# A change to a kernel

A Trainium2 kernel in raw Bass. Each change is traced through the code before it is run; then its result is given, and at the end why.

## The inputs

From the reference program:

~~~python
kernel_name = 'mk_gnn_ffn_d2_gnn_r16_4999b5'
~~~

The reference program's inputs, by name, type and shape:

~~~text
x: float32 [3125, 256]
src: int32 [100000]
dst: int32 [100000]
edge_attr_128: float32 [100000, 128]
L0_gnn_Wn: float32 [256, 256]
L0_gnn_bn: float32 [256]
L0_gnn_We: float32 [256, 128]
L0_gnn_be: float32 [256]
L0_gnn_attn: float32 [1, 1, 256]
L0_ffn_Wr: float32 [256, 8]
L0_ffn_W1s: float32 [256, 1024]
L0_ffn_b1s: float32 [1024]
L0_ffn_W2s: float32 [1024, 256]
L0_ffn_b2s: float32 [256]
L0_ffn_W1p: float32 [8, 256, 1024]
L0_ffn_b1p: float32 [8, 1024]
L0_ffn_W2p: float32 [8, 1024, 256]
L0_ffn_b2p: float32 [8, 256]
L1_gnn_W1: float32 [256, 1024]
L1_gnn_att_src1: float32 [4, 256]
L1_gnn_att_dst1: float32 [4, 256]
L1_gnn_b1: float32 [1024]
L1_gnn_gn_w: float32 [1024]
L1_gnn_gn_b: float32 [1024]
L1_gnn_gn_ms: float32 [1024]
L1_gnn_W2: float32 [1024, 256]
L1_gnn_att_src2: float32 [1, 256]
L1_gnn_att_dst2: float32 [1, 256]
L1_gnn_b2: float32 [256]
L1_ffn_router_w: float32 [8, 256]
L1_ffn_w1: float32 [8, 256, 256]
L1_ffn_b1: float32 [8, 256]
L1_ffn_w2: float32 [8, 256, 256]
L1_ffn_b2: float32 [8, 256]
~~~

## The kernel

This version passes the check below. Parts that the changes do not touch are left out, as marked.

~~~python
from contextlib import ExitStack
import concourse.bass as bass
from concourse import mybir
F32 = mybir.dt.float32
BF16 = mybir.dt.bfloat16
F16 = mybir.dt.float16
I32 = mybir.dt.int32
ALU = mybir.AluOpType
ACT = mybir.ActivationFunctionType
AX_X = mybir.AxisListType.X
P = 128
BIG = 1.0e30
N_NODES = 3125
D = 256
KD = D // P
NT = -(-N_NODES // P)
N_LAST = N_NODES - (NT - 1) * P
UNROLL = 5
# ... lines 19 to 21 left out
ER = -(-N_EDGES // EW)
CH = ER * EC
# ... lines 24 to 31 left out
def linked(eng, sem, start=0):
# ... lines 33 to 45 left out
    def sem(self, name):
        s = self.nc.alloc_semaphore(f"{self.tag}_{name}")
        self.sems.append(s)
        return s
def at(i, n=1):
    return bass.ds(i, n)
def wait_alone(eng, sem, value):
    eng.wait_ge(sem, value)
    eng.nop(nofuse=True)
def strides(eng, n, step):
    return eng.Fori(0, n - step + 1, step)
def strides_from(eng, start, end, step):
    return eng.Fori(start, end - step + 1, step)
def every_lane(row, n):
    return row.rearrange("(o n) -> o n", o=1).to_broadcast([P, n])
# ... lines 61 to 64 left out
        block = ctx.enter_context(nc.Block())
        @block.vector
        def _(dve):
            nc.vector.memset(X[:, NT - 1, :], 0.0).then_inc(zeroed, 1)
        @block.sync
        def _(sp):
            full = (NT - 1) * P
            sp.dma_start(X[:, 0:NT - 1, :], x[0:full, :].rearrange("(t p) d -> p t d", p=P)).then_inc(loaded, 16)
            sp.wait_ge(zeroed, 1)
            sp.dma_start(X[0:N_LAST, NT - 1, :], x[full:N_NODES, :]).then_inc(loaded, 16)
            sp.wait_ge(loaded, 32)
        @block.gpsimd
        def _(pool):
            link = linked(pool, pool_step)
            link(nc.gpsimd.memset(ident[:, :], 0.0))
            link(nc.gpsimd.affine_select(out=ident[:, :], in_=ident[:, :], compare_op=ALU.not_equal, fill=1.0,
                                         base=0, pattern=[[-1, P]], channel_multiplier=1))
            link(nc.gpsimd.tensor_copy(ident16[:, :], ident[:, :]))
            link(nc.gpsimd.iota(iota_p[:, :], pattern=[[0, 1]], base=0, channel_multiplier=1,
                                allow_small_or_imprecise_dtypes=True))
def project_nodes(nc, sems, tag, X, ident, weights, width, finish, xT_all=None):
    with ExitStack() as ctx:
        k = Names(nc, ctx, sems, tag)
        stats = k.sb("stats", [P, NT, 6])
        mv = k.sb("mv", [P, NT, 2])
        var = k.sb("var", [P, NT])
        std = k.sb("std", [P, NT])
        rstd = k.sb("rstd", [P, NT])
        xn = k.sb("xn", [P, UNROLL, D])
        xT = k.sb("xT", [P, UNROLL, D])
        banks = -(-width // 512)
        turned = [k.ps(f"turned{b}", [P, 512]) for b in range(2)]
        prod = [k.ps(f"prod{b}", [P, banks * 512]) for b in range(2)]
        s_stats, s_aggr, s_var = k.sem("s_stats"), k.sem("s_aggr"), k.sem("s_var")
# ... lines 99 to 105 stand in the diff
            with strides(dve, NT, UNROLL) as i:
                for u in range(UNROLL):
                    nc.vector.bn_stats(stats[:, at(i + u), :], X[:, at(i + u), :]).then_inc(s_stats, 1)
            dve.wait_ge(s_stats, NT)
            for t in range(NT):
                nc.vector.bn_aggr(mv[:, t, :], stats[:, t, :]).then_inc(s_aggr, 1)
            dve.wait_ge(s_aggr, NT)
            nc.vector.tensor_scalar(var[:, :], mv[:, :, 1], 1e-5, None, ALU.add).then_inc(s_var, 1)
# ... lines 114 to 131 stand in the diff
            nc.scalar.activation(std[:, :], var[:, :], ACT.Sqrt).then_inc(s_std, 1)
            act.sem_inc(xT_ready, 2)
            with strides(act, NT, UNROLL) as i:
                for u in range(UNROLL):
                    act.wait_ge(turned_ready, i + (u + 1 + UNROLL))
                    act.wait_ge(prod_ready, i + (u + 1))
                    last = nc.scalar.activation(xT[:, u, :], turned[u % 2][:, 0:D], ACT.Copy)
                    if xT_all is not None:
                        last = nc.scalar.activation(xT_all[:, :, bass.ds((i + u) * P, P)],
                                                    turned[u % 2][:, 0:D].rearrange("p (k n) -> p k n", k=KD),
                                                    ACT.Copy)
                    last.then_inc(xT_ready, 1)
        @block.tensor
        def _(pe):
            pe.sem_inc(turned_ready, UNROLL)
            pe.sem_inc(prod_ready, UNROLL)
            def turn(i, u):
                pe.wait_ge(xn_ready, i + (u + 1))
                pe.wait_ge(xT_ready, i + max(u + 1, 2))
                for c in range(KD):
                    last = nc.tensor.transpose(turned[u % 2][:, c * P:(c + 1) * P],
                                               xn[:, u, c * P:(c + 1) * P], ident[:, :])
# ... lines 154 to 160 stand in the diff
                        last = nc.tensor.matmul(prod[u % 2][:, n:n + m], xT[:, u, c * P:(c + 1) * P],
                                                weights(c)[:, n:n + m], start=(c == 0), stop=(c == KD - 1))
                last.then_inc(prod_ready, 1)
            with strides(pe, NT, UNROLL) as i:
                for u in range(UNROLL):
                    turn(i, u)
                    if u > 0:
                        project(i, u - 1)
                project(i, UNROLL - 1)
def edge_constants(nc, sems, g, src, dst, dpad, srclo):
    with ExitStack() as ctx:
        k = Names(nc, ctx, sems, "edge")
        src_i = k.sb("src_i", [ER, EW], I32)
        dst_i = k.sb("dst_i", [ER, EW], I32)
        lo_i = k.sb("lo_i", [ER, EW], I32)
        hi_i = k.sb("hi_i", [ER, EW], I32)
        dst_f = k.sb("dst_f", [ER, EW])
        lo_f = k.sb("lo_f", [ER, EW])
        hi_f = k.sb("hi_f", [ER, EW])
        lo_h = k.sb("lo_h", [ER, EW], F16)
        key_f = k.sb("key_f", [ER, EW])
# ... lines 182 to 192 left out
        ready, turned_ready, copied = k.sem("ready"), k.sem("turned_ready"), k.sem("copied")
        below_ready, count_ready, stored = k.sem("below_ready"), k.sem("count_ready"), k.sem("stored")
        ends_ready, pool_step, tab_ready = k.sem("ends_ready"), k.sem("pool_step"), k.sem("tab_ready")
        block = ctx.enter_context(nc.Block())
# ... lines 197 to 232 left out
        def _(dve):
# ... lines 234 to 243 left out
            link(nc.vector.scalar_tensor_tensor(out=key_f[:, :], in0=hi_f[:, :], scalar=float(KEY),
                                                in1=dst_f[:, :], op0=ALU.mult, op1=ALU.add))
# ... lines 246 to 258 left out
            for out, other in ((g.start_bias, prev), (g.end_bias, nxt)):
                link(nc.vector.tensor_tensor(out[:, :], dst_f[:, :], other[:, :], ALU.not_equal))
                link(nc.vector.tensor_scalar(out[:, :], out[:, :], -BIG, None, ALU.mult))
        turns = [(g.hi, hi_f), (g.lo, lo_f), (g.key, key_f)]
        @block.tensor
        def _(pe):
            pe.wait_ge(ready, 1)
            for n, (_, row) in enumerate(turns):
                for t in range(EC):
                    m = n * EC + t
                    if m >= 2:
                        pe.wait_ge(copied, m - 1)
                    nc.tensor.transpose(turned[m % 2][:, 0:ER], row[:, t * P:(t + 1) * P],
                                        g.ident[0:ER, 0:ER]).then_inc(turned_ready, 1)
            pe.wait_ge(below_ready, 1)
            nc.tensor.matmul(count[:, 0:NB], ones[:, :], below[:, :], start=True, stop=True).then_inc(count_ready, 1)
        @block.scalar
        def _(act):
            for n, (lane, _) in enumerate(turns):
                for t in range(EC):
                    m = n * EC + t
                    act.wait_ge(turned_ready, m + 1)
                    nc.scalar.activation(lane[:, t:CH:EC], turned[m % 2][:, 0:ER], ACT.Copy).then_inc(copied, 1)
def gnn0_project(nc, sems, g, X, a):
    with ExitStack() as ctx:
# ... lines 284 to 293 left out
        with ExitStack() as inner:
# ... lines 295 to 298 left out
            turned_ready, copied = ki.sem("turned_ready"), ki.sem("copied")
            block = inner.enter_context(nc.Block())
            @block.sync
            def _(sp):
                sp.dma_start(wn[:, :, :], a["L0_gnn_Wn"].rearrange("(k p) c -> p k c", p=P)).then_inc(loaded, 16)
                sp.dma_start(we[:, :, :], a["L0_gnn_We"].rearrange("(k p) c -> p k c", p=P)).then_inc(loaded, 16)
                sp.dma_start(attn[:, :], a["L0_gnn_attn"].rearrange("a b (k p) -> p (a b k)", p=P), allow_slow_non_contiguous=True).then_inc(loaded, 16)
                sp.dma_start(bn[:, :], a["L0_gnn_bn"].rearrange("(k p) -> p k", p=P), allow_slow_non_contiguous=True).then_inc(loaded, 16)
                sp.dma_start(be[:, :], a["L0_gnn_be"].rearrange("(k p) -> p k", p=P), allow_slow_non_contiguous=True).then_inc(loaded, 16)
                sp.dma_start(bn_row[:, :], every_lane(a["L0_gnn_bn"], D)).then_inc(loaded, 16)
            @block.vector
            def _(dve):
                dve.wait_ge(loaded, 96)
                nc.vector.tensor_tensor(bias[:, :], bn[:, :], be[:, :], ALU.add)
                for c in range(KD):
                    nc.vector.tensor_scalar(attn_wide[:, c, :], g.ones[:, :], attn[:, c:c + 1], None,
                                            ALU.mult).then_inc(bias_ready, 1)
                nc.vector.memset(g.H[:, :, D:D + 1], 1.0)
                dve.wait_ge(turned_ready, 1)
                for c in range(KD):
                    nc.vector.tensor_copy(wT[:, c, 0:D], turned[c][:, 0:D])
                    nc.vector.tensor_copy(wT[:, c, D:D + 1], small[:, c:c + 1])
                nc.vector.tensor_copy(g.const[:, :], small[:, 4:5])
                nc.vector.tensor_copy(g.v[:, :], small[:, P:2 * P])
# ... lines 323 to 341 left out
        def finish(i, psum, xn):
            nc.vector.tensor_tensor(g.H[:, at(i), 0:D], psum[:, 0:D], bn_row[:, :], ALU.add)
            return nc.vector.tensor_copy(g.HS[:, at(i)], psum[:, D:D + 1])
        project_nodes(nc, sems, "ln0", X, g.ident, lambda c: wT[:, c, :], D + 1, finish)
AT_ONCE = 16
ROWS_AT_ONCE = 2
LOOK = ROWS_AT_ONCE * EC
def edge_softmax(nc, sems, g, a):
    full = N_EDGES // P
    tail = N_EDGES - full * P
    rounds = full // AT_ONCE
    rest = full - rounds * AT_ONCE
    attr = a["edge_attr_128"]
    with ExitStack() as ctx:
        k = Names(nc, ctx, sems, "soft")
        raw = k.sb("raw", [P, 2, AT_ONCE, P])
        scaled = k.sb("scaled", [P, 2, AT_ONCE, P])
        ea = k.sb("ea", [P, CH])
# ... lines 360 to 371 left out
        scaled_ready, ea_ready, pads_clear = k.sem("scaled_ready"), k.sem("ea_ready"), k.sem("pads_clear")
# ... lines 373 to 375 left out
        score_ready, turned_ready, copied = k.sem("score_ready"), k.sem("turned_ready"), k.sem("copied")
# ... lines 377 to 389 left out
        block = ctx.enter_context(nc.Block())
        @block.sync
        def _(sp):
            with strides(sp, rounds, 2) as r:
                for u in range(2):
                    sp.wait_ge(scaled_ready, r + (u + 1))
                    rows = attr[bass.ds((r + u) * (AT_ONCE * P), AT_ONCE * P), :].rearrange("(c p) d -> p c d", p=P)
                    for half in (slice(0, P // 2), slice(P // 2, P)):
                        sp.dma_start(raw[half, u, :, :], rows[half, :, :]).then_inc(attr_in[u], 16)
            sp.wait_ge(scaled_ready, rounds + 1)
            sp.dma_start(raw[:, 0, 0:rest, :],
                         attr[rounds * AT_ONCE * P:full * P, :].rearrange("(c p) d -> p c d", p=P)).then_inc(attr_in[0], 16)
            sp.wait_ge(pads_clear, 1)
            sp.dma_start(raw[0:tail, 0, rest, :], attr[full * P:N_EDGES, :]).then_inc(attr_in[0], 16)
        @block.gpsimd
        def _(pool):
            pool.sem_inc(scaled_ready, 2)
            def scale(u, n):
                return nc.gpsimd.tensor_tensor(scaled[:, u, :, :], raw[:, u, :, :],
                                               g.v[:, :].rearrange("p (o d) -> p o d", o=1).to_broadcast([P, n, P]),
                                               ALU.mult)
            with strides(pool, rounds, 2) as r:
                for u in range(2):
                    pool.wait_ge(attr_in[u], r * 16 + 32)
                    pool.wait_ge(ea_ready, r + (u + 1))
                    scale(u, AT_ONCE).then_inc(scaled_ready, 1)
            pool.wait_ge(scaled_ready, rounds + 1)
            nc.gpsimd.memset(raw[:, 0, rest:AT_ONCE, :], 0.0).then_inc(pads_clear, 1)
            pool.wait_ge(pads_clear, 1)
            pool.wait_ge(attr_in[0], rounds * 16 + 32)
            pool.wait_ge(ea_ready, rounds + 1)
            scale(0, AT_ONCE).then_inc(scaled_ready, 1)
        @block.scalar
        def _(act):
            with strides(act, ER // ROWS_AT_ONCE, 2) as r:
                for u in range(2):
                    act.wait_ge(pick_ready, r + (u + 1))
                    act.dma_start(lo_rows[:, u, :],
                                  every_lane(g.srclo[bass.ds((r + u) * (LOOK * P), LOOK * P)], LOOK * P)
# ... lines 429 to 440 left out
        def _(pe):
            with strides(pe, ER // ROWS_AT_ONCE, 2) as r:
# ... lines 443 to 473 left out
        def _(dve):
            link = linked(dve, step)
            link(nc.vector.tensor_copy(parts[:, 0, :], g.HS[:, :]))
            link(nc.vector.tensor_tensor(left[:, :], g.HS[:, :], parts[:, 0, :], ALU.subtract))
            link(nc.vector.tensor_copy(parts[:, 1, :], left[:, :]))
            link(nc.vector.tensor_tensor(left[:, :], left[:, :], parts[:, 1, :], ALU.subtract))
            link(nc.vector.tensor_copy(parts[:, 2, :], left[:, :]))
            dve.sem_inc(pick_ready, 2)
            dve.sem_inc(found_ready, 2)
            dve.sem_inc(ea_ready, 2)
            def look_up(r, u):
                dve.wait_ge(lo_in[u], r * 8 + 16)
                dve.wait_ge(found_ready, r + (u + 1))
                nc.vector.tensor_scalar(pick_lo[:, u, :], lo_rows[:, u, :], g.iota_p[:, 0:1], None,
                                        ALU.is_equal).then_inc(pick_ready, 1)
            def select(r, u):
                chunks = bass.ds((r + u) * LOOK, LOOK)
                nc.vector.tensor_tensor(pick_hi[:, u, :, :],
                                        g.hi[:, chunks].rearrange("p (c o) -> p c o", o=1).to_broadcast([P, LOOK, NT]),
                                        g.iota_hi[:, :].rearrange("p (o h) -> p o h", o=1).to_broadcast([P, LOOK, NT]),
                                        ALU.is_equal).then_inc(sel_step, 1)
                dve.wait_ge(sums_ready, r + (u + 1))
                dve.wait_ge(sel_step, (r + u) * 2 + 1)
                nc.vector.tensor_tensor(picked[:, u, :, :], pick_hi[:, u, :, :],
                                        sums[u][:, 0:LOOK * NT].rearrange("p (c h) -> p c h", h=NT),
# ... lines 499 to 514 stand in the diff
            link(nc.vector.scalar_tensor_tensor(out=ea[:, :], in0=found[:, :], scalar=g.const[:, 0:1], in1=ea[:, :],
                                                op0=ALU.add, op1=ALU.add))
            nc.vector.scalar_tensor_tensor(out=score[:, :], in0=ea[:, :], scalar=0.01, in1=ea[:, :],
                                           op0=ALU.mult, op1=ALU.max).then_inc(score_ready, 1)
            dve.wait_ge(copied, EC)
            def carry_over(way, bias, values, edge, scan):
                link(nc.vector.tensor_reduce(ends[:, 0:1], bias[:, :], AX_X, ALU.min))
                nc.vector.tensor_copy(ends[:, 1:2], values[:, edge:edge + 1]).then_inc(ends_ready, 1)
                dve.wait_ge(line_ready, way + 1)
                link(nc.vector.tensor_copy(lines[:, :], line[:, 0:2 * ER]))
                link(nc.vector.memset(carry[:, :], -BIG))
                scan().then_inc(carry_line, 1)
                dve.wait_ge(col_ready, way + 1)
                link(nc.vector.tensor_copy(carry_in[:, :], col[0:ER, 0:1]))
            link(nc.vector.tensor_tensor_scan(run[:, :], g.start_bias[:, :], score_r[:, :], -BIG, ALU.add, ALU.max))
            carry_over(0, g.start_bias, run, EW - 1,
                       lambda: nc.vector.tensor_tensor_scan(carry[:, 1:ER + 1], lines[:, 0:ER], lines[:, ER:2 * ER],
                                                            -BIG, ALU.add, ALU.max))
            link(nc.vector.tensor_tensor_scan(run[:, :], g.start_bias[:, :], score_r[:, :], carry_in[:, 0:1],
                                              ALU.add, ALU.max))
            link(nc.vector.tensor_tensor_scan(top[:, ::-1], g.end_bias[:, ::-1], run[:, ::-1], -BIG, ALU.add, ALU.max))
# ... lines 536 to 540 left out
            nc.vector.tensor_tensor(top[:, :], score_r[:, :], top[:, :], ALU.subtract).then_inc(diff_ready, 1)
            dve.wait_ge(prob_ready, 1)
            for n in range(3):
                link(nc.vector.tensor_copy(part_h[:, :], prob[:, :]))
                nc.vector.tensor_copy(part[n][:, :], part_h[:, :]).then_inc(split_ready, 1)
                link(nc.vector.tensor_tensor(prob[:, :], prob[:, :], part_h[:, :], ALU.subtract))
RING = 16
WEIGHTED_BY_DVE = 0
def edge_matrices(nc, sems, g, X):
    with ExitStack() as ctx:
# ... lines 551 to 569 left out
        block = ctx.enter_context(nc.Block())
# ... lines 571 to 583 left out
        def _(dve):
            link = linked(dve, step)
            nc.vector.memset(zeros[:, :], 0.0).then_inc(zeroed, 1)
            def hot(b, c, item):
# ... lines 588 to 591 left out
                for n in range(WEIGHTED_BY_DVE):
                    nc.vector.tensor_scalar(lane[:, at(slot), n + 1, :], g.iota_lo[:, :], g.lo[:, at(c)],
                                            g.PT[:, at(c), n], ALU.is_equal, ALU.mult)
# ... lines 595 to 600 left out
            for t in range(NT):
                nc.vector.tensor_scalar(new[:, t % 2, :], agg[:, t + 1, 0:D], rden[:, t:t + 1], 0.0,
                                        ALU.mult, ALU.max).then_inc(new_step, 1)
# ... lines 604 to 606 left out
        def _(pool):
            nc.gpsimd.memset(AT[:, :, :], 0.0).then_inc(AT_clear, 1)
            nc.gpsimd.memset(no_rows[:, :], 0.0).then_inc(AT_clear, 1)
            n = 3 - WEIGHTED_BY_DVE
            def weigh(b, c, item):
                slot = item % RING
                wait_alone(pool, hot_ready, item + 1)
                nc.gpsimd.tensor_tensor(lane[:, at(slot), 4 - n:4, :].rearrange("p o n l -> p (o n) l"),
                                        lane[:, at(slot), 0, :].to_broadcast([P, n, P]),
                                        g.PT[:, at(c), 3 - n:3].rearrange("p o n -> p (o n)").rearrange(
                                            "p (n o) -> p n o", o=1).to_broadcast([P, n, P]),
                                        ALU.mult).then_inc(weighted_ready, 1)
            all_items(pool, weigh)
        @block.tensor
        def _(pe):
            pe.wait_ge(zeroed, 1)
            pe.wait_ge(AT_clear, 2)
            pe.sem_inc(item_done, RING)
# ... lines 625 to 659 left out
        def _(act):
            act.sem_inc(drained, 2)
            act.sem_inc(agg_kept, 1)
            def keep(i):
                nc.scalar.activation(agg[:, at(i), :], abank[0][:, 0:D + 1], ACT.Copy).then_inc(agg_kept, 1)
            with act.Fori(0, NT) as i:
                act.wait_ge(stored, i * 16 + 16)
                for s in range(SUB):
# ... lines 668 to 671 left out
                    mine = bass.ds(s * DB, DB)
# ... lines 673 to 680 left out
        def _(sp):
            sp.wait_ge(AT_clear, 2)
            for q in range(0, SLOT_TILES, GROUP):
                sp.dma_start(g.slot_rows[q * P:(q + GROUP) * P, :].rearrange("(t p) d -> p t d", p=P),
                             no_rows[:, :].rearrange("p (o d) -> p o d", o=1).to_broadcast([P, GROUP, D])
                             ).then_inc(cleared, 16)
            sp.wait_ge(cleared, SLOT_TILES // GROUP * 16)
            sp.sem_inc(stored, 32)
# ... lines 689 to 696 left out
def gnn1_tables(nc, sems, g, X, a):
    with ExitStack() as ctx:
        k = Names(nc, ctx, sems, "tab1")
        wa = k.sb("wa", [P, KD, 2 * H1])
        with ExitStack() as inner:
            ki = Names(nc, inner, sems, "prep1")
            att = [ki.sb(f"att{n}", [P, H1, D]) for n in range(2)]
            prod = ki.sb("prod", [P, H1, D])
# ... lines 705 to 709 left out
            def _(sp):
                sp.dma_start(g.W1[:, :, :], a["L1_gnn_W1"].rearrange("(k p) n -> p k n", p=P)).then_inc(loaded, 16)
                for n, name in enumerate(("L1_gnn_att_src1", "L1_gnn_att_dst1")):
                    sp.dma_start(att[n][:, :, :].rearrange("p h c -> p (h c)"),
                                 every_lane(a[name].rearrange("h c -> (h c)"), H1 * D)).then_inc(loaded, 16)
                sp.dma_start(b1rows[:, :], a["L1_gnn_b1"].rearrange("(j p) -> j p", p=P)).then_inc(loaded, 16)
            @block.vector
            def _(dve):
                link = linked(dve, step)
                dve.wait_ge(loaded, 64)
                for n in range(2):
                    for c in range(KD):
                        link(nc.vector.tensor_tensor(prod[:, :, :], att[n][:, :, :],
                                                     g.W1[:, c, :].rearrange("p (h c) -> p h c", h=H1), ALU.mult))
                        link(nc.vector.tensor_reduce(wa[:, c, n * H1:(n + 1) * H1], prod[:, :, :], AX_X, ALU.add))
# ... lines 725 to 730 left out
            def _(pe):
                pe.wait_ge(loaded, 64)
                nc.tensor.transpose(turned[:, 0:H1 * KD], b1rows[:, :],
                                    g.ident[0:H1 * KD, 0:H1 * KD]).then_inc(turned_ready, 1)
        def finish(i, psum, xn):
            nc.vector.tensor_copy(g.XN[:, at(i), 0:D], xn)
            return nc.vector.tensor_copy(g.AL[:, at(i), :], psum[:, 0:2 * H1])
        project_nodes(nc, sems, "ln1", X, g.ident, lambda c: wa[:, c, :], 2 * H1, finish)
# ... lines 739 to 744 left out
        turned_ready, copied, stored = k.sem("turned_ready"), k.sem("copied"), k.sem("stored")
        block = ctx.enter_context(nc.Block())
        @block.tensor
        def _(pe):
            for j in range(n):
                if j >= 2:
                    pe.wait_ge(copied, j - 1)
                nc.tensor.transpose(turned[j % 2][:, 0:P], table[:, :, j], g.ident[:, :]).then_inc(turned_ready, 1)
        @block.scalar
        def _(act):
            for j in range(n):
                act.wait_ge(turned_ready, j + 1)
                nc.scalar.activation(row[:, j, :], turned[j % 2][:, 0:P], ACT.Copy).then_inc(copied, 1)
        @block.sync
        def _(sp):
            for j in range(n):
                sp.wait_ge(copied, j + 1)
                sp.dma_start(dram[j].rearrange("(t p) -> t p", p=P), row[:, j, :]).then_inc(stored, 16)
            sp.wait_ge(stored, n * 16)
def gat_heads(nc, sems, g):
    UN = H1
    with ExitStack() as ctx:
# ... lines 767 to 789 left out
        block = ctx.enter_context(nc.Block())
# ... lines 791 to 799 left out
        def _(sp):
            sp.dma_start(als[:, :, :].rearrange("p h n -> p (h n)"),
                         every_lane(g.al_rows[0:H1, :].rearrange("h n -> (h n)"), H1 * NT * P)).then_inc(rows_in, 16)
            def load(i):
                sp.dma_start(C[:, parity(i), :].rearrange("p o n -> p (o n)"),
                             g.ct[at(i), :, :].rearrange("o p n -> p (o n)")).then_inc(c_in, 16)
                sp.dma_start(ar[:, parity(i), :, :].rearrange("p o h d -> p (o h) d"),
                             g.al_rows[H1:2 * H1, bass.ds(i * P, P)].rearrange("(o h) d -> o h d", o=1)
                             .to_broadcast([P, H1, P])).then_inc(c_in, 16)
# ... lines 809 to 825 left out
        def _(pool):
            def body(i, first=False, last=False):
                for h in range(H1):
                    n = i * UN + h
                    if not (first and h < 2):
                        wait_alone(pool, A_ready, n - 1)
                    if h == 0:
                        wait_alone(pool, c_in, i * 32 + 32)
                    nc.gpsimd.tensor_tensor(
                        work[h % 2][:, :].rearrange("p (t d) -> p t d", d=P),
                        g.AL[:, :, h:h + 1].to_broadcast([P, NT, P]),
                        ar[:, parity(i), h, :].to_broadcast([P, NT, P]), ALU.add).then_inc(u_ready, 1)
            tiles(pool, body)
# ... lines 839 to 958 left out
        def _(dve):
            def self_loops(i):
                dve.wait_ge(c_in, i * 32 + 32)
                mine = C[:, parity(i), bass.ds(i * P, P)].rearrange("p o n -> p (o n)")
                nc.vector.tensor_tensor(mine, mine, g.ident[:, :], ALU.add).then_inc(loops_in, 1)
            def top(i, h):
# ... lines 965 to 968 left out
                nc.vector.tensor_tensor_reduce(out=absent[:, :], in0=als[:, h, :], in1=absT[:, 0:NT * P], scale=1.0,
                                               scalar=-3.0e38, op0=ALU.subtract, op1=ALU.max,
                                               accum_out=mx[:, h:h + 1]).then_inc(step, 1)
            def tops(i):
# ... lines 973 to 977 left out
                nc.vector.scalar_tensor_tensor(out=m[:, :], in0=m[:, :], scalar=SLOPE1, in1=m[:, :],
                                               op0=ALU.mult, op1=ALU.max).then_inc(step, 1)
                dve.wait_ge(step, i * per + H1 + 2)
                for h in range(H1):
                    last = nc.vector.tensor_scalar(m_diag[:, h, :], g.ident[:, :], m[:, h:h + 1], None, ALU.mult)
                last.then_inc(tops_ready, 1)
            def less_max(i, h):
                dve.wait_ge(u_ready, i * UN + h + 1)
                nc.vector.scalar_tensor_tensor(out=work[h % 2][:, :], in0=work[h % 2][:, :], scalar=SLOPE1,
                                               in1=work[h % 2][:, :], op0=ALU.mult, op1=ALU.max).then_inc(v_ready, 1)
# ... lines 988 to 991 left out
                nc.vector.tensor_tensor(w3, w3, mrow[:, h * P:(h + 1) * P].rearrange("p (o d) -> p o d", o=1)
                                        .to_broadcast([P, NT, P]), ALU.subtract).then_inc(w_ready, 1)
            def weigh(i, h, early):
# ... lines 995 to 998 left out
                nc.vector.scalar_tensor_tensor(out=A[h % 2][:, :, :].rearrange("p t d -> p (t d)"),
                                               in0=work[h % 2][:, :], scalar=1.0,
                                               in1=C[:, parity(i), :].rearrange("p o n -> p (o n)"),
                                               op0=ALU.min, op1=ALU.mult).then_inc(A_ready, 1)
# ... lines 1003 to 1040 left out
def normalise_hidden(nc, sems, g, a):
    J = H1 * KD
    with ExitStack() as ctx:
# ... lines 1044 to 1049 left out
        prod = k.sb("prod", [P, J, D])
# ... lines 1051 to 1058 left out
        nT = [k.sb(f"nT{b}", [P, J, P]) for b in range(UNROLL)]
# ... lines 1060 to 1064 left out
        block = ctx.enter_context(nc.Block())
        @block.sync
        def _(sp):
            for n, name in enumerate(("L1_gnn_gn_w", "L1_gnn_gn_b", "L1_gnn_gn_ms")):
                sp.dma_start(par_rows[n * J:(n + 1) * J, :], a[name].rearrange("(j p) -> j p", p=P)).then_inc(loaded, 16)
            sp.dma_start(w2[:, :, 0:D], a["L1_gnn_W2"].rearrange("(j p) n -> p j n", p=P)).then_inc(loaded, 16)
            for n, name in enumerate(("L1_gnn_att_src2", "L1_gnn_att_dst2")):
                sp.dma_start(att[n][:, :], every_lane(a[name].rearrange("h c -> (h c)"), D)).then_inc(loaded, 16)
            with strides(sp, NT, UNROLL) as i:
                for u in range(UNROLL):
                    sp.dma_start(hT[:, at(i + u), :, :].rearrange("p o j d -> p (o j d)"),
                                 g.h1[at(i + u), :, :].rearrange("o p n -> p (o n)")).then_inc(h_in, 16)
        @block.vector
        def _(dve):
            link = linked(dve, step)
            dve.wait_ge(loaded, 96)
            for n in range(2):
                link(nc.vector.tensor_tensor(prod[:, :, :], w2[:, :, 0:D],
                                             att[n][:, :].rearrange("p (o c) -> p o c", o=1).to_broadcast([P, J, D]),
                                             ALU.mult))
                link(nc.vector.tensor_reduce(w2[:, :, D + n:D + n + 1], prod[:, :, :], AX_X, ALU.add))
# ... lines 1086 to 1091 left out
            link(nc.vector.tensor_scalar(mean[:, :], mean[:, :], 1.0 / N_NODES, None, ALU.mult))
            link(nc.vector.tensor_tensor(shift[:, :], mean[:, :], par[:, 2, :], ALU.mult))
            nc.vector.tensor_scalar(shift[:, :], shift[:, :], -1.0, None, ALU.mult).then_inc(shift_ready, 1)
# ... lines 1095 to 1097 left out
            nc.vector.tensor_scalar(var[:, :], var[:, :], 1.0 / N_NODES, 1e-5, ALU.mult, ALU.add).then_inc(var_ready, 1)
            dve.wait_ge(std_ready, 1)
            link(nc.vector.reciprocal(scale[:, :], std[:, :]))
            link(nc.vector.tensor_tensor(scale[:, :], scale[:, :], par[:, 0, :], ALU.mult))
            link(nc.vector.tensor_tensor(bias[:, :], scale[:, :], shift[:, :], ALU.mult))
            nc.vector.tensor_tensor(bias[:, :], bias[:, :], par[:, 1, :], ALU.add).then_inc(scale_ready, 1)
            dve.sem_inc(p_taken, 2)
            with strides(dve, NT, UNROLL) as i:
                for u in range(UNROLL):
                    dve.wait_ge(p_ready, i + (u + 1 + UNROLL))
# ... lines 1108 to 1110 left out
        def _(act):
# ... lines 1112 to 1125 left out
            with strides(act, NT, UNROLL) as i:
                for u in range(UNROLL):
# ... lines 1128 to 1133 left out
        def _(pe):
            pe.wait_ge(loaded, 96)
            nc.tensor.transpose(turned[:, 0:3 * J], par_rows[:, :], g.ident[0:3 * J, 0:3 * J]).then_inc(turned_ready, 1)
            pe.sem_inc(p_ready, UNROLL)
            with strides(pe, NT, UNROLL) as i:
                for u in range(UNROLL):
                    pe.wait_ge(n_ready, i + (u + 1))
                    pe.wait_ge(p_taken, i + max(u + 1, 2))
                    for j in range(J):
                        last = nc.tensor.matmul(prod_bank[u % 2][:, 0:D + 2], nT[u][:, j, :], w2[:, j, :],
                                                start=(j == 0), stop=(j == J - 1))
                    last.then_inc(p_ready, 1)
    rows_of(nc, sems, "rows2", g, g.AL, 2, g.al_rows)
CBUF = 4
def gat_single(nc, sems, g, X, a):
    with ExitStack() as ctx:
# ... lines 1150 to 1169 left out
        block = ctx.enter_context(nc.Block())
        PAIR = 2
        def tiles(eng, body):
            for i in range(3):
                body(i, i % 2)
            with strides_from(eng, 3, NT - 4, PAIR) as i:
# ... lines 1176 to 1184 left out
        def _(sp):
            sp.dma_start(als[:, :], every_lane(g.al_rows[0], NT * P)).then_inc(rows_in, 16)
            sp.dma_start(b2row[:, :], every_lane(a["L1_gnn_b2"], D)).then_inc(rows_in, 16)
            def load(i):
                sp.dma_start(C[:, slot(i), :].rearrange("p o n -> p (o n)"),
                             g.ct[at(i), :, :].rearrange("o p n -> p (o n)")).then_inc(c_in, 16)
                sp.dma_start(ar[:, slot(i), :].rearrange("p o d -> p (o d)"),
                             every_lane(g.al_rows[1, bass.ds(i * P, P)], P)).then_inc(c_in, 16)
# ... lines 1193 to 1206 left out
        def _(pool):
            def body(i, b):
                if not (isinstance(i, int) and i < 2):
                    wait_alone(pool, A_ready, i - 1)
                wait_alone(pool, c_in, i * 32 + 32)
                nc.gpsimd.tensor_tensor(work[b][:, :].rearrange("p (t d) -> p t d", d=P),
                                        g.AL[:, :, 0:1].to_broadcast([P, NT, P]),
                                        ar[:, slot(i), :].to_broadcast([P, NT, P]), ALU.add).then_inc(u_ready, 1)
            tiles(pool, body)
# ... lines 1216 to 1261 left out
        def _(dve):
            PER = 3
            def self_loops(i):
                dve.wait_ge(c_in, i * 32 + 32)
                mine = C[:, slot(i), bass.ds(i * P, P)].rearrange("p o n -> p (o n)")
                nc.vector.tensor_tensor(mine, mine, g.ident[:, :], ALU.add).then_inc(loops_in, 1)
            def top(i):
# ... lines 1269 to 1271 left out
                nc.vector.tensor_tensor_reduce(out=junk[:, :], in0=als[:, :], in1=absT[:, 0:NT * P], scale=1.0,
                                               scalar=-3.0e38, op0=ALU.subtract, op1=ALU.max,
# ... lines 1274 to 1277 left out
                nc.vector.scalar_tensor_tensor(out=m[:, :], in0=m[:, :], scalar=SLOPE1, in1=m[:, :],
                                               op0=ALU.mult, op1=ALU.max).then_inc(step, 1)
                dve.wait_ge(step, i * PER + 3)
                nc.vector.tensor_scalar(m_diag[:, :], g.ident[:, :], m[:, 0:1], None, ALU.mult).then_inc(tops_ready, 1)
            def less_max(i, b):
                dve.wait_ge(u_ready, i + 1)
                nc.vector.scalar_tensor_tensor(out=work[b][:, :], in0=work[b][:, :], scalar=SLOPE1,
                                               in1=work[b][:, :], op0=ALU.mult, op1=ALU.max).then_inc(v_ready, 1)
# ... lines 1286 to 1288 left out
                nc.vector.tensor_tensor(w3, w3, mrow[:, 0:P].rearrange("p (o d) -> p o d", o=1)
                                        .to_broadcast([P, NT, P]), ALU.subtract).then_inc(w_ready, 1)
            def weigh(i, b):
# ... lines 1292 to 1294 left out
                nc.vector.scalar_tensor_tensor(out=A[b][:, :, :].rearrange("p t d -> p (t d)"),
                                               in0=work[b][:, :], scalar=1.0,
                                               in1=C[:, slot(i), :].rearrange("p o n -> p (o n)"),
                                               op0=ALU.min, op1=ALU.mult).then_inc(A_ready, 1)
            def add_output(i, b):
# ... lines 1300 to 1302 left out
                nc.vector.scalar_tensor_tensor(out=X[:, at(i), :], in0=agg[b][:, 0:D], scalar=rd[:, 0:1],
                                               in1=X[:, at(i), :], op0=ALU.mult, op1=ALU.add).then_inc(added, 1)
# ... lines 1305 to 1321 left out
            nc.vector.tensor_tensor(X[:, :, :], X[:, :, :], b2row[:, :].rearrange("p (o d) -> p o d", o=1)
                                    .to_broadcast([P, NT, D]), ALU.add)
E = 8
def moe(nc, sems, tag, g, X, F, router, w1, b1, w2, b2, shared=None, residual=False):
    KF = F // P
    S = 0 if shared is None else 1
    n_exp = E + S
    with ExitStack() as ctx:
        k = Names(nc, ctx, sems, tag)
        m = Kept()
        m.xn = k.sb("xn", [P, NT, D])
# ... lines 1333 to 1338 left out
        with ExitStack() as route_ctx:
# ... lines 1340 to 1344 left out
            def finish(i, psum, xn):
                last = nc.vector.tensor_copy(logits[:, at(i), :], psum[:, 0:E])
                last = nc.vector.tensor_copy(m.xn[:, at(i), :], xn)
                if residual:
                    last = nc.vector.tensor_tensor(X[:, at(i), :], X[:, at(i), :], xn, ALU.add)
                return last
            project_nodes(nc, sems, tag + "_ln", X, g.ident, lambda c: wr[:, c, :], E, finish, xT_all=m.xT)
# ... lines 1352 to 1354 left out
    S = 0 if shared is None else 1
# ... lines 1356 to 1361 left out
        loaded, turned_ready = k.sem("loaded"), k.sem("turned_ready")
        block = ctx.enter_context(nc.Block())
# ... lines 1364 to 1366 left out
        def _(sp):
            if transposed:
                sp.dma_start(rrows[:, :], router).then_inc(loaded, 16)
            else:
                sp.dma_start(wr[:, :, :], router.rearrange("(k p) e -> p k e", p=P)).then_inc(loaded, 16)
            sp.dma_start(b1rows[S * KF:rows, :], b1.rearrange("e (f p) -> (e f) p", p=P)).then_inc(loaded, 16)
            sp.dma_start(b2r[S:S + E, :], b2).then_inc(loaded, 16)
            if S:
                sp.dma_start(b1rows[0:KF, :], shared[1].rearrange("(f p) -> f p", p=P)).then_inc(loaded, 16)
                sp.dma_start(b2r[0:1, :], shared[3].rearrange("(o n) -> o n", o=1)).then_inc(loaded, 16)
            sp.wait_ge(loaded, total)
        @block.tensor
        def _(pe):
            pe.wait_ge(loaded, total)
            last = nc.tensor.transpose(turned[:, 0:rows], b1rows[:, :], g.ident[0:rows, 0:rows])
            if transposed:
                for c in range(KD):
                    last = nc.tensor.transpose(turned[:, P + c * E:P + (c + 1) * E], rrows[:, c * P:(c + 1) * P],
                                               g.ident[0:E, 0:E])
            last.then_inc(turned_ready, 1)
        @block.vector
        def _(dve):
            dve.wait_ge(turned_ready, 1)
            nc.vector.tensor_copy(b1c[:, :], turned[:, 0:rows])
            if transposed:
                nc.vector.tensor_copy(wr[:, :, :], turned[:, P:P + KD * E].rearrange("p (k e) -> p k e", k=KD))
def route(nc, sems, tag, g, X, logits, m, b2r, n_exp, S):
    shape = [P, NT, E]
    weight = m.weight
    def over_experts(t):
        return t[:, :].rearrange("p (t o) -> p t o", o=1).to_broadcast(shape)
    with ExitStack() as ctx:
# ... lines 1399 to 1404 left out
        earlier = k.sb("earlier", [P, P])
# ... lines 1406 to 1416 left out
        both = k.sb("both", shape)
# ... lines 1418 to 1424 left out
        weight_ready, turned_ready = k.sem("weight_ready"), k.sem("turned_ready")
        wT_ready, bias_ready, added = k.sem("wT_ready"), k.sem("bias_ready"), k.sem("added")
        block = ctx.enter_context(nc.Block())
        @block.gpsimd
        def _(pool):
            nc.gpsimd.iota(rank[:, :], pattern=[[-1, E]], base=E, channel_multiplier=0,
                           allow_small_or_imprecise_dtypes=True).then_inc(rank_ready, 1)
            nc.gpsimd.iota(iota_row[:, :], pattern=[[1, P]], base=0, channel_multiplier=0,
                           allow_small_or_imprecise_dtypes=True).then_inc(rank_ready, 1)
        @block.scalar
        def _(act):
            act.wait_ge(shifted, 1)
            nc.scalar.activation(prob[:, :, :], rest[:, :, :], ACT.Exp).then_inc(exp_ready, 1)
            for t in range(NT):
                act.wait_ge(turned_ready, t + 1)
                nc.scalar.activation(wT[:, t, :], turned[t % 2][0:n_exp, 0:P], ACT.Copy).then_inc(wT_ready, 1)
        @block.vector
        def _(dve):
            link = linked(dve, step)
            link(nc.vector.tensor_reduce(top[:, :], logits[:, :, :], AX_X, ALU.max))
            nc.vector.tensor_tensor(rest[:, :, :], logits[:, :, :], over_experts(top), ALU.subtract).then_inc(shifted, 1)
            dve.wait_ge(exp_ready, 1)
            link(nc.vector.tensor_reduce(total[:, :], prob[:, :, :], AX_X, ALU.add))
            link(nc.vector.reciprocal(total[:, :], total[:, :]))
            link(nc.vector.tensor_tensor(prob[:, :, :], prob[:, :, :], over_experts(total), ALU.mult))
            link(nc.vector.tensor_copy(rest[:, :, :], prob[:, :, :]))
            dve.wait_ge(rank_ready, 2)
            for n in range(2):
                link(nc.vector.tensor_reduce(top[:, :], rest[:, :, :], AX_X, ALU.max))
                link(nc.vector.tensor_tensor(same[:, :, :], rest[:, :, :], over_experts(top), ALU.is_equal))
                link(nc.vector.tensor_tensor(same[:, :, :], same[:, :, :],
                                             rank[:, :].rearrange("p (o e) -> p o e", o=1).to_broadcast(shape), ALU.mult))
                link(nc.vector.tensor_reduce(top[:, :], same[:, :, :], AX_X, ALU.max))
                link(nc.vector.tensor_tensor(first[n][:, :, :], same[:, :, :], over_experts(top), ALU.is_equal))
                if n == 0:
                    link(nc.vector.tensor_copy(both[:, :, :], first[0][:, :, :]))
                    link(nc.vector.scalar_tensor_tensor(out=rest[:, :, :], in0=first[0][:, :, :], scalar=-2.0,
                                                        in1=rest[:, :, :], op0=ALU.mult, op1=ALU.add))
# ... lines 1463 to 1466 left out
            link(nc.vector.tensor_tensor(prob[:, :, :], prob[:, :, :], both[:, :, :], ALU.mult))
            link(nc.vector.tensor_reduce(total[:, :], prob[:, :, :], AX_X, ALU.add))
# ... lines 1469 to 1472 left out
            nc.vector.tensor_tensor(weight[:, :, S:n_exp], prob[:, :, :], over_experts(total), ALU.mult).then_inc(weight_ready, 1)
# ... lines 1474 to 1477 left out
            link(nc.vector.tensor_tensor_scan(run[:, :, :].rearrange("p e t -> p (e t)"),
                                              not_first[:, :, :].rearrange("p e t -> p (e t)"),
                                              count[:, :, :].rearrange("p e t -> p (e t)"), 0.0, ALU.mult, ALU.add))
            link(nc.vector.tensor_tensor(place[:, :, :], run[:, :, :], count[:, :, :], ALU.subtract))
# ... lines 1482 to 1488 left out
            link(nc.vector.tensor_tensor_scan(ends[:, :], ones[:, 0:E], tiles[:, :], 0.0, ALU.mult, ALU.add))
            link(nc.vector.memset(m.tile_range[:, :], 0))
            link(nc.vector.tensor_copy(m.tile_range[0:1, 1:E + 1], ends[0:1, :]))
            link(nc.vector.tensor_tensor(ends[:, :], ends[:, :], tiles[:, :], ALU.subtract))
            link(nc.vector.tensor_scalar(ends[:, :], ends[:, :], float(P), None, ALU.mult))
            link(nc.vector.tensor_tensor(place[:, :, :], place[:, :, :],
                                         ends[:, :].rearrange("p (e o) -> p e o", o=1).to_broadcast([P, E, NT]), ALU.add))
            for n in range(2):
                link(nc.vector.tensor_tensor(rest[:, :, :], first[n][:, :, :],
                                             place[:, :, :].rearrange("p e t -> p t e"), ALU.mult))
                link(nc.vector.tensor_reduce(top[:, :], rest[:, :, :], AX_X, ALU.add))
                link(nc.vector.tensor_copy(m.slot[:, n, :], top[:, :]))
                link(nc.vector.tensor_tensor(rest[:, :, :], first[n][:, :, :], weight[:, :, S:n_exp], ALU.mult))
                link(nc.vector.tensor_reduce(m.slot_weight[:, n, :], rest[:, :, :], AX_X, ALU.add))
# ... lines 1503 to 1528 left out
def experts(nc, sems, tag, g, X, m, w1, w2, shared, KF, n_exp):
    S = n_exp - E
    F = KF * P
    nh = min(4, KF)
    before = BEFORE if S else 0
    groups = NT // GROUP
    slot_groups = SLOT_TILES // GROUP
    with ExitStack() as ctx:
# ... lines 1537 to 1545 left out
        scattered, turned_ready, turned_kept = k.sem("scattered"), k.sem("turned_ready"), k.sem("turned_kept")
# ... lines 1547 to 1551 left out
        block = ctx.enter_context(nc.Block())
        def bound(eng, e):
            return eng.value_load(m.tile_range[0:1, e], min_val=0, max_val=SLOT_TILES - 1)
        def routed(eng, body, expert_end=lambda hi: None):
            with strides(eng, E, 2) as e:
# ... lines 1557 to 1564 left out
        def _(sp):
# ... lines 1566 to 1575 left out
            for q in range(slot_groups):
                if q >= 2:
                    sp.wait_ge(turned_ready, (q - 1) * GROUP)
                sp.dma_start(m.xn[:, (q % 2) * GROUP:(q % 2 + 1) * GROUP, :],
                             g.slot_rows[q * GROUP * P:(q + 1) * GROUP * P, :].rearrange("(t p) d -> p t d", p=P)
                             ).then_inc(rows_in[q % 2], 16)
            with strides_from(sp, 2, E, 2) as n:
# ... lines 1583 to 1593 left out
        def _(pool):
            for t in range(NT):
                for n in range(2):
                    pool.indirect_dma_start(g.slot_rows[:, :], bass.IndirectOffsetOnAxis(m.slot[:, n, t:t + 1], 0),
                                            m.xn[:, t, :], None).then_inc(scattered, 16)
            pool.wait_ge(stored, 32)
            for t in range(NT):
                for n in range(2):
                    pool.indirect_dma_start(xgT[:, 2 * t + n, :], None, g.slot_rows[:, :],
                                            bass.IndirectOffsetOnAxis(m.slot[:, n, t:t + 1], 0)
                                            ).then_inc(gathered[t // GROUP], 16)
        @block.tensor
        def _(pe):
            pe.sem_inc(gelu_done, nh)
            pe.sem_inc(y_kept, 1)
# ... lines 1609 to 1620 left out
            def share(first, items, start):
                with pe.Fori(0, items) as j:
                    multiply(2, start + j, lambda c: m.xT[:, c, bass.ds((j + first) * P, P)])
# ... lines 1624 to 1626 left out
            with strides(pe, slot_groups, 2) as q:
                for u in range(2):
                    pe.wait_ge(rows_in[u], q * 8 + 16)
                    for j in range(GROUP):
                        pe.wait_ge(turned_kept, q * GROUP + (u * GROUP + j + 1))
                        for c in range(KD):
                            last = nc.tensor.transpose(turned[(u * GROUP + j) % 2][:, c * P:(c + 1) * P],
                                                       m.xn[:, u * GROUP + j, c * P:(c + 1) * P], g.ident[:, :])
                        last.then_inc(turned_ready, 1)
            pe.wait_ge(turned_kept, SLOT_TILES + 2)
            with strides(pe, E, 2) as e:
                lo = bound(pe, at(e))
                for b in range(2):
# ... lines 1640 to 1644 left out
                    pe.sem_inc(expert_done, 1)
# ... lines 1646 to 1649 left out
        def _(act):
            act.sem_inc(h_used, KF)
# ... lines 1652 to 1666 left out
        def _(dve):
# ... lines 1668 to 1675 left out
            dve.sem_inc(turned_kept, 2)
            with strides(dve, SLOT_TILES, 2) as t:
# ... lines 1678 to 1686 left out
            dve.sem_inc(all_kept, 1)
            def combine(q):
                dve.wait_ge(gathered[q], 2 * GROUP * 16)
                for n in range(2):
                    if q + n > 0:
                        dve.wait_ge(added, (q * 2 + n) * GROUP)
                    for t in range(q * GROUP, (q + 1) * GROUP):
                        nc.vector.scalar_tensor_tensor(out=X[:, t, :], in0=xgT[:, 2 * t + n, :],
                                                       scalar=m.slot_weight[:, n, t:t + 1], in1=X[:, t, :],
                                                       op0=ALU.mult, op1=ALU.add).then_inc(added, 1)
# ... lines 1697 to 1708 left out
def build(nc, a, out):
    sems = []
    with ExitStack() as ctx:
        k = Names(nc, ctx, sems, "kept")
        g = Kept()
        X = k.sb("X", [P, NT, D])
# ... lines 1715 to 1770 left out
        block = ctx.enter_context(nc.Block())
        @block.sync
        def _(sp):
            full = (NT - 1) * P
            sp.dma_start(out[0:full, :].rearrange("(t p) d -> p t d", p=P), X[:, 0:NT - 1, :]).then_inc(stored, 16)
            sp.dma_start(out[full:N_NODES, :], X[0:N_LAST, NT - 1, :]).then_inc(stored, 16)
            sp.wait_ge(stored, 32)
# ... lines 1778 to 1795 left out
~~~

## The check

Each version is built for the chip and then run in the instruction-level simulator with its race detector on. The run must end, and the outputs must be finite and agree with the reference within bounds. A version can fail by a data race, a semaphore race, a deadlock, NaN or inf, wrong values, a read of memory that it has not written, or a refusal by the build. The simulator fills memory that was never written with NaN and refuses most reads of bytes that still belong to an earlier tile.

## Change 1, to the kernel above

~~~diff
--- before.py
+++ after.py
@@ -99,7 +99,7 @@
         s_std, s_rstd = k.sem("s_std"), k.sem("s_rstd")
         turned_ready, xT_ready = k.sem("turned_ready"), k.sem("xT_ready")
         prod_ready, finished = k.sem("prod_ready"), k.sem("finished")
-        xn_ready = k.sem("xn_ready")
+        centred, xn_ready = k.sem("centred"), k.sem("xn_ready")
         block = ctx.enter_context(nc.Block())
         @block.vector
         def _(dve):
@@ -114,18 +114,22 @@
             dve.wait_ge(s_std, 1)
             nc.vector.reciprocal(rstd[:, :], std[:, :]).then_inc(s_rstd, 1)
             dve.wait_ge(s_rstd, 1)
-            dve.sem_inc(finished, 2)
-            def finish_tile(i, u):
-                dve.wait_ge(prod_ready, i + (u + 1 + UNROLL))
-                finish(i + u, prod[u % 2], xn[:, u, :]).then_inc(finished, 1)
+            dve.sem_inc(finished, UNROLL)
             with strides(dve, NT, UNROLL) as i:
                 for u in range(UNROLL):
-                    dve.wait_ge(turned_ready, i + (u + 1))
-                    nc.vector.tensor_scalar(xn[:, u, :], X[:, at(i + u), :], mv[:, at(i + u), 0],
-                                            rstd[:, at(i + u)], ALU.subtract, ALU.mult).then_inc(xn_ready, 1)
-                    if u > 0:
-                        finish_tile(i, u - 1)
-                finish_tile(i, UNROLL - 1)
+                    dve.wait_ge(prod_ready, i + (u + 1 + UNROLL))
+                    finish(i + u, prod[u % 2], xn[:, u, :]).then_inc(finished, 1)
+        @block.gpsimd
+        def _(pool):
+            pool.wait_ge(s_rstd, 1)
+            with strides(pool, NT, UNROLL) as i:
+                for u in range(UNROLL):
+                    wait_alone(pool, finished, i + (u + 1))
+                    nc.gpsimd.tensor_tensor(xn[:, u, :], X[:, at(i + u), :].rearrange("p o d -> p (o d)"),
+                                            mv[:, at(i + u), 0].to_broadcast([P, D]), ALU.subtract).then_inc(centred, 1)
+                    wait_alone(pool, centred, i + (u + 1))
+                    nc.gpsimd.tensor_tensor(xn[:, u, :], xn[:, u, :], rstd[:, at(i + u)].to_broadcast([P, D]),
+                                            ALU.mult).then_inc(xn_ready, 1)
         @block.scalar
         def _(act):
             act.wait_ge(s_var, 1)
@@ -154,7 +158,7 @@
                 last.then_inc(turned_ready, 1)
             def project(i, u):
                 pe.wait_ge(xT_ready, i + (u + 3))
-                pe.wait_ge(finished, i + max(u + 1, 2))
+                pe.wait_ge(finished, i + (max(u - 1, 0) + UNROLL))
                 for n in range(0, width, 512):
                     m = min(512, width - n)
                     for c in range(KD):
@@ -499,16 +503,20 @@
                                         ALU.mult).then_inc(sel_step, 1)
                 dve.wait_ge(sel_step, (r + u) * 2 + 2)
                 nc.vector.tensor_reduce(found[:, chunks], picked[:, u, :, :], AX_X, ALU.add).then_inc(found_ready, 1)
-            with strides(dve, ER // ROWS_AT_ONCE, 2) as r:
+            with strides(dve, rounds, 2) as r:
+                for u in range(2):
+                    look_up(r, u)
+                for u in range(2):
+                    dve.wait_ge(scaled_ready, r + (u + 3))
+                    nc.vector.tensor_reduce(ea[:, bass.ds((r + u) * AT_ONCE, AT_ONCE)], scaled[:, u, :, :],
+                                            AX_X, ALU.add).then_inc(ea_ready, 1)
+                for u in range(2):
+                    select(r, u)
+            with strides_from(dve, rounds, ER // ROWS_AT_ONCE, 2) as r:
                 for u in range(2):
                     look_up(r, u)
                 for u in range(2):
                     select(r, u)
-            with strides(dve, rounds, 2) as r:
-                for u in range(2):
-                    dve.wait_ge(scaled_ready, r + (u + 3))
-                    nc.vector.tensor_reduce(ea[:, bass.ds((r + u) * AT_ONCE, AT_ONCE)], scaled[:, u, :, :],
-                                            AX_X, ALU.add).then_inc(ea_ready, 1)
             dve.wait_ge(scaled_ready, rounds + 3)
             link(nc.vector.tensor_reduce(ea[:, rounds * AT_ONCE:CH], scaled[:, 0, :, :], AX_X, ALU.add))
             dve.wait_ge(found_ready, ER // ROWS_AT_ONCE + 2)
~~~

### Trace

1. Hunks in order.
   - Semaphores: `centred` is added in `project_nodes`.
   - Vector loop: normalisation and `finish_tile` go, the preload of `finished` becomes `UNROLL`, and only finishing remains. A new Pool block writes `xn[:, u, :]` in two passes, reading `X`, `mv` and `rstd`.
   - `project`: its wait on `finished` is re-based for the PSUM banks `prod[u % 2]`.
   - `edge_softmax`, Vector: the reductions of `scaled` move between `look_up` and `select` for r below `rounds`. A `strides_from(dve, rounds, ER // ROWS_AT_ONCE, 2)` loop follows.

2. Are the Pool operands legal and shaped alike? `X[:, at(i + u), :]` is [P,1,D] and flattens to [128,256]. `mv[:, at(i + u), 0]` and `rstd[:, at(i + u)]` are [128,1], broadcast to [128,256]; the output is `xn[:, u, :]`, [128,256]. All of these come from `k.sb` or `X`, so they are SBUF. The PSUM ban on GpSimd in the Trainium skill's PSUM page is not touched. Each start lies in partition 0, fp32 throughout.

3. Are `mv` and `rstd` written before Pool reads them? Vector waits `s_aggr >= NT`, then writes `var`. Scalar writes `std`, Vector waits `s_std`, and `reciprocal(...).then_inc(s_rstd, 1)` follows. Pool opens with `pool.wait_ge(s_rstd, 1)`. That increment comes after all 25 `bn_aggr` results by Vector's own waits, so both operands are covered.

4. The two Pool passes touch the same bytes. The first ends in `.then_inc(centred, 1)` and the second sits behind `wait_alone(pool, centred, i + (u + 1))`. Tile 0 waits 1, tile 12 (i=10, u=2) waits 13, tile 24 waits 25. One increment per tile matches. The GPSIMD page of the Trainium skill says consecutive Pool instructions are no barrier between cores; here the completion wait supplies the order.

5. Can Pool overwrite an `xn` slot still in use? `finished` starts at 5. Tiles 0 to 4 wait for 1 to 5 and pass once the preload lands. Tile 5 (i=5, u=0) waits 6, so tile 0 must be finished. Tile 24 waits 25, which is tiles 0 to 19. Slot 4's previous tile is 19. A finish follows `prod_ready`, which follows `xT_ready`, which follows the transposes that read `xn`; the finish itself, where it reads `xn`, reads it last. The removed `turned_ready` wait is therefore replaced by a stronger one. Vector's finish for tile t sees Pool's second pass through `xn_ready`, turn, copy, matmul and `prod_ready`.

6. The PSUM banks: `prod[u % 2]` with UNROLL 5 means u=4 and the next u=0 share bank set 0. The new wait `i + (max(u - 1, 0) + UNROLL)` minus the preload of 5 demands i, i, i+1, i+2, i+3 finished tiles for u=0 to 4. For i=5, u=0 that is five tiles, including tile 4. For u=2 it includes tile 5, the last user of bank set 0. For u=4 it includes tile 7. The old expression minus its preload of 2 gives i, i, i+1, i+2, i+3, the same demands.

7. Does the ring of waits stall? Tensor runs turn 0, turn 1, project 0, and so on to project 4, then turn 5. Turn 5 needs `xn_ready >= 6`, hence finish 0. Finish 0 needs `prod_ready >= 6`: preload 5 plus project 0, already issued earlier in Tensor's order. At the end, finish 24 needs 30 = 5 + 25. Scalar's waits have the same preload. No cycle appears.

8. With `residual`, finish rewrites `X[:, at(i)]`. Could Pool be reading that tile? Pool's read of tile t precedes its `xn_ready`, and finish t follows that. Later Pool tiles read other rows. The only `finished` increments come from Vector, and `xn_ready` now has Pool as its sole source, so no wait mixes writers.

9. Interleaved softmax, first trip: `look_up(0, 0)` and `look_up(0, 1)` wait `found_ready` 1 and 2, preloaded to 2. Then `scaled_ready` is awaited at 3 and 4, preload 2 plus Pool's rounds 0 and 1. Pool needs `ea_ready` 1 and 2, preloaded. The raw loads depend only on `scaled_ready`. The next trip has Pool at `ea_ready` 3 and 4, from Vector's first two reductions, and nothing there depends on `select`. The last trip r = rounds - 2 waits rounds + 2 at most, which Pool reaches. Buffer `scaled[:, u]` is released by `ea_ready` as before.

10. Do the two loops cover exactly the lookups? The first issues `rounds` of them, the second the rest up to `ER // ROWS_AT_ONCE`. This needs `ER // 2 >= rounds`, since Scalar issues loads only for `ER // ROWS_AT_ONCE` lookups. `N_EDGES`, `EW` and `EC` stand in lines left out.

11. What do printed shapes fix? `ea[:, rounds * AT_ONCE:CH]` receives 16 columns, so CH = 16(rounds + 1). `strides(..., 2)` in pairs makes `rounds` even and ER // 2 even. With CH = ER × EC, ER // 2 = 8(rounds + 1) / EC. For EC up to 8 this exceeds `rounds`, and the difference of two even numbers is even, so the second loop is exact. `sums[u][:, 0:LOOK * NT]` is 50 × EC columns; if one 512-column bank holds it, EC is at most 10. EC of 9 or 10 could put ER // 2 under `rounds`. A loop starting at `rounds` and ending at `ER // ROWS_AT_ONCE` fits the larger lookup count.

12. Tail: `dve.wait_ge(scaled_ready, rounds + 3)` needs Pool's final scale, which waits `ea_ready >= rounds + 1` against 2 + rounds available. `found_ready` must reach ER // 2 + 2, met when step 10's coverage holds. Reductions and selects write separate tensors `ea` and `found`, so the new order changes no value.

13. Weighing: the arithmetic (X - mean) × rstd is unchanged. The riskiest new access is Pool's write to `xn[:, u, :]` while finish reads the old tile, closed by `wait_alone(pool, finished, i + (u + 1))` against the preload of 5. The remaining doubt is the hidden ratio of lookups to rounds. The printed lines show no certain fault, so a pass is forecast.

Verdict before the run: it passes the check (chance of passing: 76 in 100).

### Result

The version passed the check.

## Why change 1 passed

A near version failed with a data race:

~~~text
PsumBankConflict: PSUM bank conflict (core 0): PE WRITE(ln0_prod0) and the earlier DVE READ(ln0_prod0) both use PSUM bank 2, partitions 0-31, and nothing orders them: the earlier instruction is DVE instruction #96 and engine PE is only synchronized with DVE instructions through #94.
Prior Instruction I-524 : DVE TensorCopy out=[dt.float32@e_HS_set:R[DVE_tmp_527][[25, 128], [1, 1]]] in=[dt.float32@ln0_prod0_set+256:[[512, 128], [1, 1]]]  update:S[ln0_finished]++1
[cut]
~~~

From that version to this one:

~~~diff
--- before.py
+++ after.py
@@ -159,5 +159,5 @@
             def project(i, u):
                 pe.wait_ge(xT_ready, i + (u + 3))
-                pe.wait_ge(finished, i + (u - 1 + UNROLL))
+                pe.wait_ge(finished, i + (max(u - 1, 0) + UNROLL))
                 for n in range(0, width, 512):
                     m = min(512, width - n)
~~~

The likeliest place to break was the product bank that tile `u=0` takes over. With `UNROLL` 5 and `prod[u % 2]`, `u=4` and the next trip's `u=0` both use `prod[0]`, so matmul `u=0` must follow the finish of tile i-1.

`finished` now starts at 5 (`dve.sem_inc(finished, UNROLL)`). `pe.wait_ge(finished, i + (max(u - 1, 0) + UNROLL))` at i=5, u=0 waits for 10: five finishes, tiles 0 to 4.

The near version waited for `i + (u - 1 + UNROLL)`, which is 9 there: tiles 0 to 3 only. From `u=1` on the two expressions agree. No other wait on Tensor's way reaches that finish: before it, `turn` of tile 6 waits `xn_ready` 7, and Pool's tile 6 needed only tiles 0 and 1 finished.

Its message fits. The earlier read is the `TensorCopy` of `ln0_prod0` column 256, the copy in `gnn0_project`'s `finish`, which increments `ln0_finished`. PE knew DVE only through #94; `finish` has two instructions per tile, so #94 is likely the copy of the tile before.

The rule, stated by the message and by the skill's PSUM page, is that two engines on one bank and quadrant must be ordered. The near version on a chip: not run.

The trace in hindsight. The forecast was right. Step 6 decided it: its demands i, i, i+1, i+2, i+3 recount correctly, and its "For i=5, u=0 that is five tiles, including tile 4" is exactly what the near version lacked.

Step 9 is false in "The raw loads depend only on `scaled_ready`": the load of the last `tail` rows also waits `pads_clear` 1. The slip is harmless, since Pool's `memset` supplies it.

Step 13 names the `xn` write as riskiest; the near run failed on `prod`, which step 6 had closed.

Steps 10 to 12 rest on left-out `N_EDGES`, `EW` and `EC`. The pass settles that doubt: the run ended with right values, so the lookup split holds for these shapes.

To carry over. When a semaphore's preload changes in a loop whose unroll is odd but whose PSUM banks alternate in twos, recompute each wait minus the preload, above all at `u=0`, where the bank's last user is the last tile of the previous trip.
